# A change to a kernel

A Trainium2 kernel in raw Bass. Each change is traced through the code before it is run; then its result is given, and at the end why.

## The inputs

From the reference program:

~~~python
kernel_name = 'mk_cond_seq_d2_seqx_r8_5b48ae'
~~~

The reference program's inputs, by name, type and shape:

~~~text
x: float32 [32, 128, 128]
cond_1024: float32 [32, 128]
mask_BxSxSx11_ik0: int32 [32, 128, 128, 11]
L0_cond_W_mod: float32 [128, 768]
L0_cond_b_mod: float32 [768]
L0_cond_W_qkv: float32 [128, 3072]
L0_cond_W_out: float32 [1024, 128]
L0_cond_b_out: float32 [128]
L0_cond_W1: float32 [128, 512]
L0_cond_b1: float32 [512]
L0_cond_W2: float32 [512, 128]
L0_cond_b2: float32 [128]
L1_cond_W_self: float32 [128, 256]
L1_cond_b_self: float32 [128]
L1_cond_w_bias: float32 [11]
L1_cond_b_bias: float32 []
L1_cond_Wq: float32 [2, 128, 128]
L1_cond_bq: float32 [2, 128]
L1_cond_Wk: float32 [2, 128, 128]
L1_cond_bk: float32 [2, 128]
L1_cond_Wout: float32 [2, 16, 8, 128]
L1_cond_bout: float32 [2, 128]
~~~

## The kernel

This version passes the check below. Parts that the changes do not touch are left out, as marked.

~~~python
import numpy as np
import concourse.bass as bass
from concourse import mybir
from contextlib import ExitStack
B, T, D = 32, 128, 128
PAIRS = B // 2
HEADS, DH = 16, 64
INNER = HEADS * DH
CHUNKS = INNER // 128
MLP = 512
MCH = MLP // 128
EPS = 1e-5
QSCALE = DH ** -0.5
NG = 20
L = 11
GH, GD = 16, 8
GSCALE = float(GD) ** -0.5
# ... lines 18 to 23 stand in the diff
ALU = mybir.AluOpType
ACT = mybir.ActivationFunctionType
AX = mybir.AxisListType
class Kept:
    pass
class Programs:
    def __init__(self, sync=None, gpsimd=None, tensor=None, scalar=None, vector=None, **parts):
        self.sync, self.gpsimd, self.tensor, self.scalar, self.vector = sync, gpsimd, tensor, scalar, vector
        self.parts = parts
class Step:
    def __init__(self, half, par):
        self.half, self.par, self.n = half, par, half * 2 + par
def zero_wait(eng, s, value):
    if not isinstance(value, int) or value > 0:
        eng.wait_ge(s, value)
KEPT = 11
def setup_phase(nc, g, a, ctx):
    def sb(name, shape, dt=F32):
        return ctx.enter_context(nc.sbuf_tensor(name, shape, dt))
    def sem(name):
        return ctx.enter_context(nc.semaphore(name))
# ... lines 45 to 54 left out
    rows = sb("rows_sb", [B, ROWS, 128])
# ... lines 56 to 67 left out
    rows_stored = sem("rows_stored")
# ... lines 69 to 97 left out
        for dst, src in kept:
            sp.dma_start(dst, src).then_inc(g.kept_loaded, 16)
    def gpsimd(pool):
        pool.memset(g.ident[:], 0.0).then_inc(ident_steps, 1)
        pool.wait_ge(ident_steps, 1)
        pool.affine_select(out=g.ident[:], in_=g.ident[:], compare_op=ALU.not_equal, fill=1.0, base=0,
                           pattern=[[-1, 128]], channel_multiplier=1).then_inc(ident_steps, 1)
        small = [(b2T[:], a["b2T"]),
                 (b_gate[:], a["b_mod"][ROW_OF * 128:ROW_OF * 128 + 128].partition_broadcast(B)),
                 (b_out[:], a["b_out"].partition_broadcast(B))]
        for dst, src in small:
            pool.dma_start(dst, src).then_inc(small_loaded, 16)
# ... lines 110 to 116 stand in the diff
        for n in ORDER:
            act.wait_ge(wqkv_loaded[n], 16)
            cols = slice(n * SPLIT, (n + 1) * SPLIT)
# ... lines 120 to 157 left out
    def tensor(pe):
        pe.wait_ge(silu_steps, 3)
        pe.wait_ge(wmod_loaded, 16)
        for n, j in enumerate(COL_OF):
            last = pe.matmul(col_ps[:, n, :], w_mod[:, j, :], siluT[:], start=True, stop=True)
        last.then_inc(cols_ready, 1)
        pe.matmul(row_ps[:, 0, :], siluT[:], w_mod[:, ROW_OF, :], start=True, stop=True)
# ... lines 165 to 174 stand in the diff
        return ctx.enter_context(nc.semaphore(name))
    x_in = sb("x_in", [128, 2, D])
    gate = sb("gate_msa", [128, 2, D])
    gate_b = sb("gate_b_out", [128, 2, D])
    x_gb = sb("x_gb", [128, 2, D])
    stats = sb("ln_stats", [128, 2, 6])
    meanvar = sb("ln_meanvar", [128, 2, 2])
    rstd = sb("ln_rstd", [128, 2])
# ... lines 183 to 189 stand in the diff
    v = sb("v", [128, 2, INNER])
    neg_max = sb("neg_max", [128, 2, 8])
    p = sb("p", [128, 2, 8, T])
    p_sum = sb("p_sum", [128, 2, 8])
# ... lines 194 to 200 stand in the diff
    proj_ps = [g.bank[3][:, 512 * n:512 * n + 512] for n in range(2)]
    x_loaded = sem("x_loaded")
    residual_loaded = sem("residual_loaded")
    x1_stored = g.x1_stored
# ... lines 205 to 208 left out
    xhat_ready = sem("xhat_ready")
# ... lines 210 to 215 stand in the diff
    max_ready = sem("max_ready")
    exp_done = sem("exp_done")
    rsum_ready = sem("rsum_ready")
    p_ready = sem("p_ready")
    turn_full = [sem(f"turn_full{n}") for n in range(2)]
    turn_saved = [sem(f"turn_saved{n}") for n in range(2)]
    x1_ready = sem("x1_ready")
    V1, XT, OUT, QK0, QK1, V0 = ((0, 1), 2, 3, (4, 5, 6, 7), (8, 9, 11, 12), (10, 13))
    TASKS = 14
# ... lines 225 to 233 left out
        done = [(j, t) for j in range(-1, i + 1) for t in range(k % 2, TASKS, 2) if in_body(j, t)]
        return sum(1 for task in done if task <= (i, k))
    def wait_saved(eng, i, k):
        eng.wait_ge(proj_saved[k % 2], task_count(i, k))
    def wait_bank(eng, i, k):
        zero_wait(eng, proj_saved[k % 2], task_count(i, k) - 1)
    def more(i, k):
        return not isinstance(i, int) or 0 <= i + k < PAIRS
    def run_bodies(eng, body):
        body(0)
        with eng.Fori(1, PAIRS - 2) as i:
# ... lines 245 to 259 stand in the diff
        def rstd_of(i):
            pool.wait_ge(ln_stats_made, i * 4 + 4)
# ... lines 262 to 296 stand in the diff
            wait_bank(pe, i, XT)
            for b in range(2):
                last = pe.transpose(proj_ps[0][:, b * T:b * T + T], xhat[:, b, :], g.ident[:])
# ... lines 300 to 418 left out
        project_v(-1, V0[1], 0, 1)
# ... lines 420 to 425 stand in the diff
            act.wait_ge(proj_full[k % 2], task_count(i, k))
            act.activation(dst, proj_ps[k % 2], ACT.Copy).then_inc(proj_saved[k % 2], 1)
# ... lines 428 to 435 left out
        def exps(i, unit, first, count):
# ... lines 437 to 439 left out
            for m in range(first, first + count):
                j, e = m // 2, m % 2
                act.activation(p[:, par, m, :], s_ps[par][:, e, j, :], ACT.Exp,
                               bias=neg_max[:, par, 4 * e + j:4 * e + j + 1],
                               accum_out=p_sum[:, par, m:m + 1]).then_inc(exp_done, 1)
        def body(i):
            nxt = more(i, 1)
            save_turned(i, 0)
# ... lines 448 to 453 stand in the diff
            if nxt:
# ... lines 455 to 487 left out
    def vector(dve):
# ... lines 489 to 495 left out
        def ln_apply(i):
            dve.wait_ge(ln_rstd_made, i + 1)
            for b in range(2):
                dve.tensor_scalar(xhat[:, b, :], x_in[:, b, :], meanvar[:, b, 0:1], rstd[:, b:b + 1],
                                  ALU.subtract, ALU.mult).then_inc(xhat_ready, 1)
        def modulate(i):
            dve.tensor_copy(shsc[:], g.modT[:, bass.ds(i * 2 + 2, 2), 0:2]
                            if not isinstance(i, int) else g.modT[:, 2 * i + 2:2 * i + 4, 0:2]
# ... lines 504 to 533 stand in the diff
        def save_oT(i, unit):
            half, b = unit // 2, unit % 2
            dve.wait_ge(turn_full[0], i * 8 + (2 * unit + 2))
            dve.tensor_copy(oT[:, b, 4 * half:4 * half + 4, :].rearrange("p c t -> p (c t)"),
                            t_ps[0]).then_inc(turn_saved[0], 1)
        def residual(i):
# ... lines 540 to 567 stand in the diff
                dve.wait_ge(ln_stats_made, i * 4 + 10)
# ... lines 569 to 583 stand in the diff
        for n in range(2):
# ... lines 585 to 601 left out
        ln_aggregate()
# ... lines 603 to 614 stand in the diff
def step_from(s, k):
    return Step(s.half + (s.par + k) // 2, (s.par + k) % 2)
def more(s, k):
    return not isinstance(s.n, int) or 0 <= s.n + k < PAIRS
def ffn_phase(nc, g, ctx, graph):
    def sb(name, shape, dt=F32):
        return ctx.enter_context(nc.sbuf_tensor(name, shape, dt))
    def sem(name):
        return ctx.enter_context(nc.semaphore(name))
    def sems(name):
        return [sem(f"{name}{n}") for n in range(2)]
    x_in = sb("f_x_in", [128, 2, 2, D])
# ... lines 627 to 636 left out
    xT = sb("f_xT", [128, 2, T])
    xT_hi = sb("f_xT_hi", [128, 2 * T], F32R)
    xT_lo = sb("f_xT_lo", [128, 2 * T], F32R)
# ... lines 640 to 645 left out
    x_loaded, res_loaded = sems("f_x_loaded"), sems("f_res_loaded")
# ... lines 647 to 652 left out
    xhat_ready = sem("f_xhat_ready")
# ... lines 654 to 657 left out
    xT_split = sem("f_xT_split")
# ... lines 659 to 661 left out
    gated = sem("f_gated")
    turned_back = sem("f_turned_back")
    x2_ready = sem("f_x2_ready")
    def run_bodies(eng, body, start_graph):
        for n in range(-1, 4):
            body(Step(n // 2, n % 2))
        with eng.Fori(2, PAIRS // 2 - 2) as r:
            body(Step(r, 0))
            body(Step(r, 1))
        for n in range(PAIRS - 4, PAIRS + 2):
            if n == PAIRS and start_graph:
                start_graph(eng)
            body(Step(n // 2, n % 2))
    def sync(sp):
        def load_x(s):
            sp.dma_start(x_in[:, s.par], g.x1_p[s.n]).then_inc(x_loaded[s.par], 16)
        def body(s):
            if more(s, 4):
                sp.wait_ge(xhat_ready, step_from(s, 2).n * 2 + 2)
                load_x(step_from(s, 4))
# ... lines 682 to 688 stand in the diff
        def load_res(s):
            pool.dma_start(x_res[:, s.par], g.x1_p[s.n]).then_inc(res_loaded[s.par], 16)
        def rstd_of(s):
            pool.wait_ge(meanvar_made, s.n * 2 + 2)
            pool.tensor_tensor(rstd[:], meanvar[:, :, 1], ln_const[:, 0], ALU.add).then_inc(var_eps, 1)
# ... lines 694 to 698 left out
        def body(s):
            if more(s, 2):
                rstd_of(step_from(s, 2))
            if more(s, -2):
                store(step_from(s, -2))
                if more(s, 0):
                    load_res(s)
        if first:
# ... lines 707 to 709 left out
            body(Step(-1, 0))
# ... lines 711 to 717 stand in the diff
            zero_wait(pe, modulated, s.n)
# ... lines 719 to 743 left out
        def body(s):
            if more(s, 0):
                hidden(s, 0)
            if more(s, 1):
                turn(step_from(s, 1))
            if more(s, 0):
                hidden(s, 2)
            if more(s, -2):
                turn_back(step_from(s, -2))
            if more(s, -1):
                output(step_from(s, -1))
# ... lines 755 to 780 left out
        def body(s):
            if more(s, 0):
                gelu(s, 0)
            if more(s, 1):
                modulate(step_from(s, 1))
            if more(s, 0):
                gelu(s, 2)
            if more(s, -1):
                gate(step_from(s, -1))
        run_bodies(act, body, graph.parts["save_first"])
    def vector(dve, first=False):
# ... lines 792 to 799 left out
        def normalise(s):
            dve.wait_ge(rstd_made, s.n + 1)
            for b in range(2):
                dve.tensor_scalar(xhat[:, b, :], x_in[:, s.par, b, :], meanvar[:, b, 0:1], rstd[:, b:b + 1],
                                  ALU.subtract, ALU.mult).then_inc(xhat_ready, 1)
# ... lines 805 to 820 left out
        def body(s):
            if more(s, 2):
                moments(step_from(s, 2))
            if more(s, 1):
                copy_cols(mod_cols, step_from(s, 1), mod_cols_ready)
            if more(s, -1):
                copy_cols(gate_cols, step_from(s, -1), gate_cols_ready)
            if more(s, -2):
                residual(step_from(s, -2))
            if more(s, 1):
                split(step_from(s, 1))
            if more(s, 2):
                normalise(step_from(s, 2))
# ... lines 834 to 837 left out
    return Programs(sync=sync, gpsimd=gpsimd, tensor=tensor, scalar=scalar, vector=vector,
                    rstd_first=lambda pool: gpsimd(pool, True), normalise_first=lambda dve: vector(dve, True))
def graph_phase(nc, g, ctx):
    def sb(name, shape, dt=F32):
        return ctx.enter_context(nc.sbuf_tensor(name, shape, dt))
    def sem(name):
        return ctx.enter_context(nc.semaphore(name))
    def sems(name):
        return [sem(f"{name}{n}") for n in range(2)]
    HC = 128 // NG
    KC = HC * NG
# ... lines 849 to 871 stand in the diff
    self_nat = sb("g_self", [128, 2, 2, D])
    self_b = sb("g_self_b", [128, 2, 2, D])
    b_gsum = sb("g_b_sum", [128, D])
    xT = sb("g_xT", [128, 2 * T])
# ... lines 876 to 890 left out
    aff_ps = [g.bank[n][:].rearrange("p (d c) -> p d c", d=2)[:, :, 0:HM]
              .rearrange("p d (h m) -> p d h m", h=GH) for n in range(2)]
    out_ps = [g.bank[n][:, 0:2 * GH * GW].rearrange("p (d h v) -> p d h v", d=2, h=GH) for n in range(2)]
# ... lines 894 to 907 stand in the diff
    self_b_ready = sem("g_self_b_ready")
    kv6_ready = sem("g_kv6_ready")
    misc_full = sems("g_misc_full")
    misc_saved = sems("g_misc_saved")
# ... lines 912 to 916 left out
    exp_done = sem("g_exp_done")
    wT_full = sems("g_wT_full")
    wT_saved = sems("g_wT_saved")
    out_full = sem("g_out_full")
    r_sum_ready = sem("g_r_sum_ready")
    o_ready = sem("g_o_ready")
# ... lines 923 to 935 stand in the diff
        eng.wait_ge(misc_full[k % 2], task_count(s, k))
        return misc_ps[k % 2], misc_saved[k % 2]
    def wait_free(eng, s, k):
        zero_wait(eng, misc_saved[k % 2], task_count(s, k) - 1)
        return misc_ps[k % 2], misc_full[k % 2]
    def run_bodies(eng, body, start=-1):
        for n in range(start, 4):
            body(Step(n // 2, n % 2))
        with eng.Fori(2, PAIRS // 2 - 2) as r:
            body(Step(r, 0))
            body(Step(r, 1))
        for n in range(PAIRS - 4, PAIRS + 1):
# ... lines 948 to 955 stand in the diff
        steps = 1
        for c in range(GCH):
            heads = min(HC, GH - c * HC)
            part = v_mask[:, c * HC:c * HC + heads, :]
            for base, mult, step_h in ((0, 1, -NG), (NG - 1, -1, NG)):
# ... lines 961 to 963 left out
                steps += 1
# ... lines 965 to 976 stand in the diff
                dve.tensor_copy(v_block[:, n, b, :, :, GD],
                                v_mask[:, :, 0].unsqueeze(1).broadcast_to([KC, 2, GH]))
        dve.tensor_scalar(q_bias[:], g.gqk_b[:, 0:2], GSCALE, None, ALU.mult)
        dve.tensor_tensor(b_gsum[:], g.b_gout[:, 0:D], g.b_gout[:, D:2 * D], ALU.add).then_inc(consts_set, 1)
    def sync(sp):
        def load(s):
# ... lines 983 to 1001 stand in the diff
            sp.wait_ge(g.x2_stored[n], 16)
            load(Step(0, n))
        for n in range(2):
# ... lines 1005 to 1011 stand in the diff
            pool.tensor_tensor(k_block[:, s.par, b], g.blockmask[:].rearrange("p (h m) -> p h m", h=GH).unsqueeze(1)
                               .broadcast_to([128, 2, GH, NG]),
                               kT[:, :, b, :].unsqueeze(2).broadcast_to([128, 2, GH, NG]),
                               ALU.mult).then_inc(k_block_ready, 1)
        def sum_outputs(s):
            pool.wait_ge(o_ready, unit_count(s, 1))
            pool.tensor_tensor(o_sum[:], o[:, s.par, :, 0, :], o[:, s.par, :, 1, :],
                               ALU.add).then_inc(o_added, 1)
            pool.wait_ge(o_added, s.n * 2 + 1)
            pool.tensor_tensor(o_sum[:], o_sum[:], self_b[:, s.par], ALU.add).then_inc(o_added, 1)
        def add_output_bias(s):
            zero_wait(pool, o_added, s.n * 2 - 2)
# ... lines 1024 to 1033 stand in the diff
        def load_res(s):
            pool.dma_start(x_res[:, s.par], g.x2_p[s.n]).then_inc(res_loaded[s.par], 16)
        def body(s):
            if more(s, 1):
                block_keys(step_from(s, 1), 0)
                block_keys(step_from(s, 1), 1)
            if more(s, -1):
# ... lines 1041 to 1055 stand in the diff
            pool.wait_ge(g.x2_stored[n], 16)
            load_res(Step(0, n))
        run_bodies(pool, body, 0)
        for n in range(2):
            pool.wait_ge(y_stored[n], PAIRS // 2 * 16)
    def tensor(pe, first=False):
# ... lines 1062 to 1073 left out
        def turn_self(s):
            bank, full = wait_free(pe, s, SELFT)
            for b in range(2):
                last = pe.transpose(bank[:, b * T:b * T + T], self_nat[:, s.par, b, :], g.ident[:])
            last.then_inc(full, 1)
        def keys(s):
            wait_saved(pe, s, SELFT)
            bank, full = wait_free(pe, s, K)
# ... lines 1082 to 1095 stand in the diff
            for d in range(2):
                last = pe.matmul(bank[:, d * 2 * T:d * 2 * T + 2 * T], g.gqk_w[:, d, :],
                                 selfT[:].rearrange("p b t -> p (b t)"), start=True, stop=True)
            last.then_inc(full, 1)
        def values(s, b):
            pe.wait_ge(kv6_ready, s.n + 1)
            bank, full = wait_free(pe, s, V[b])
# ... lines 1103 to 1123 left out
        def weights_v(s, b):
            wait_saved(pe, s, V[b])
            for d in range(2):
                pe.wait_ge(wT_saved[d], unit_count(s, b))
                for c in range(GCH):
                    rows = min(KC, HM - c * KC)
                    heads = slice(c * HC, c * HC + rows // NG)
# ... lines 1131 to 1135 left out
        def body(s):
# ... lines 1137 to 1143 stand in the diff
            if nxt:
# ... lines 1145 to 1162 left out
        if first:
            turn_x(zero)
            self_features(zero)
            turn_self(zero)
            return
# ... lines 1168 to 1181 stand in the diff
        def save_selfT(s):
            src, saved = wait_full(act, s, SELFT)
            act.activation(selfT[:].rearrange("p b t -> p (b t)"), src[:, 0:2 * T], ACT.Copy).then_inc(saved, 1)
        def copy_keys(s):
            wait_saved(act, s, SELFT)
# ... lines 1187 to 1214 left out
        def body(s):
            here, nxt, second = more(s, 0), more(s, 1), more(s, 2)
            if nxt:
                save_k(step_from(s, 1))
            if here:
# ... lines 1220 to 1235 stand in the diff
                save_selfT(step_from(s, 2))
            if nxt:
# ... lines 1238 to 1245 stand in the diff
        run_bodies(act, body)
    def vector(dve, first=False):
        def sum_rows(s):
            dve.wait_ge(x_loaded[s.par], s.half * 16 + 16)
            dve.reduce_sum(row_sum[:], x_in[:, s.par], AX.X).then_inc(summed, 1)
# ... lines 1251 to 1253 left out
        def add_self_terms(s):
            dve.wait_ge(nonzero_ready, s.n + 1)
            dve.wait_ge(q_row_loaded[s.par], s.half * 16 + 16)
            for b in range(2):
                dve.scalar_tensor_tensor(out=self_add[:, b, :], in0=q_row[:, s.par, b, :],
                                         scalar=nonzero[:, b:b + 1], in1=g.b_self[:], op0=ALU.mult,
                                         op1=ALU.add).then_inc(self_add_ready, 1)
        def save_self(s):
            dve.wait_ge(self_add_ready, s.n * 2 + 2)
            zero_wait(dve, self_b_ready, s.n - 1)
# ... lines 1264 to 1284 stand in the diff
                              src[0:KC, 0:2 * GH * GD].rearrange("p (d h v) -> p d h v", d=2, h=GH),
# ... lines 1286 to 1295 stand in the diff
            dve.wait_ge(biased, unit_count(s, b))
            dve.reduce_max(by_head(w_max[:, b]), aff_ps[b], AX.X).then_inc(max_ready, 1)
# ... lines 1298 to 1300 left out
        def invert_sums(s, b):
            dve.wait_ge(out_full, unit_count(s, b))
            dve.reciprocal(r_sum[:, b], out_ps[b][:, :, :, GD]).then_inc(r_sum_ready, 1)
# ... lines 1304 to 1308 left out
        def finish(s):
# ... lines 1310 to 1312 left out
            flat = lambda t: t.rearrange("p b f -> p (b f)")
            dve.scalar_tensor_tensor(out=flat(y[:, s.par]), in0=flat(o_sum[:]), scalar=0.0,
                                     in1=flat(x_res[:, s.par]), op0=ALU.max, op1=ALU.add).then_inc(y_ready, 1)
        def body(s):
            here, nxt, second = more(s, 0), more(s, 1), more(s, 2)
# ... lines 1318 to 1326 stand in the diff
            if second:
# ... lines 1328 to 1345 left out
        if first:
# ... lines 1347 to 1349 left out
            save_self(zero)
            return
# ... lines 1352 to 1358 stand in the diff
        def sb(name, shape, dt=F32):
            return ctx.enter_context(nc.sbuf_tensor(name, shape, dt))
# ... lines 1361 to 1366 left out
        g.x_p, g.x1_p, g.x2_p, g.out_p = of_pairs(a["x"]), of_pairs(x1_d), of_pairs(x2_d), of_pairs(a["out"])
        g.rows_p = g.rows_d.rearrange("(i b) r f -> i b r f", b=2)
        g.adj = a["mask"]
        g.ident = sb("ident", [128, 128])
# ... lines 1371 to 1384 left out
        g.w_bias = sb("w_bias_sb", [128, L])
        g.b_bias = sb("b_bias_sb", [128, 1])
        g.blockmask = sb("blockmask", [128, GH * NG])
        g.kept_loaded = ctx.enter_context(nc.semaphore("kept_loaded"))
# ... lines 1389 to 1402 stand in the diff
                attention.sync(sp)
                ffn.sync(sp)
# ... lines 1405 to 1458 left out
~~~

## The check

Each version is built for the chip and then run in the instruction-level simulator with its race detector on. The run must end, and the outputs must be finite and agree with the reference within bounds. A version can fail by a data race, a semaphore race, a deadlock, NaN or inf, wrong values, a read of memory that it has not written, or a refusal by the build. The simulator fills memory that was never written with NaN and refuses most reads of bytes that still belong to an earlier tile.

## Change 1, to the kernel above

~~~diff
--- before.py
+++ after.py
@@ -18,6 +18,8 @@
 NEG = -9000000000000000.0
 ROWS = 3
 COLS = 6
+BM = 2 * NG
+ROWCH = B * NG // 128
 F32 = mybir.dt.float32
 F32R = mybir.dt.float32r
 I32 = mybir.dt.int32
@@ -110,7 +112,8 @@
     def store_rows(pool):
         pool.wait_ge(g.row_steps, ROWS)
         pool.dma_start(g.rows_d, rows[:]).then_inc(rows_stored, 16)
-        pool.wait_ge(rows_stored, 16)
+    def wait_rows(sp):
+        sp.wait_ge(rows_stored, 16)
     def scalar(act):
         act.wait_ge(cond_loaded, 16)
         act.activation(sigT[:], cT[:], ACT.Exp, scale=-1.0).then_inc(sig_exp, 1)
@@ -165,10 +168,88 @@
         pe.wait_ge(wself_loaded, 16)
         pe.matmul(row_ps[:, 1, :], cT[:], g.w_self[:, 1, :], start=True, stop=True).then_inc(rows_ready, 1)
         pe.wait_ge(ident_steps, 2)
-    return Programs(sync=sync, gpsimd=gpsimd, tensor=tensor, scalar=scalar, store_rows=store_rows,
+    return Programs(sync=sync, gpsimd=gpsimd, tensor=tensor, scalar=scalar, store_rows=store_rows, wait_rows=wait_rows,
                     make_silu=make_silu, save_columns=save_columns, save_rows=save_rows, split=split,
                     split_w1=split_w1)
-def attention_phase(nc, g, ctx, setup, ffn, graph):
+def edge_phase(nc, g, ctx):
+    def sem(name):
+        return ctx.enter_context(nc.semaphore(name))
+    TS = T // PAIRS
+    CELLS = BM + ROWCH * TS
+    raw = g.early[:, 0:CELLS * L].bitcast(I32).rearrange("p (r l) -> p r l", l=L)
+    val = g.early[:, CELLS * L:2 * CELLS * L].rearrange("p (r l) -> p r l", l=L)
+    off = g.early[:, 0:PAIRS * BM]
+    cells_loaded = sem("e_cells_loaded")
+    cells_cast = sem("e_cells_cast")
+    cells_summed = sem("e_cells_summed")
+    cells_weighted = sem("e_cells_weighted")
+    labels_summed = sem("e_labels_summed")
+    sums_turned = sem("e_sums_turned")
+    off_made = sem("e_off_made")
+    adj_p = g.adj.rearrange("(i b) t m l -> i b t m l", b=2)
+    MAIN = 16
+    REST = NG - MAIN
+    LOADS = 1 + ROWCH
+    def sums_of(i, which):
+        at = bass.ds(i * TS, TS) if not isinstance(i, int) else slice(i * TS, i * TS + TS)
+        return g.sums[:, which].rearrange("p (j t) -> p j t", j=CELLS // TS)[:, :, at]
+    def load(sp, i):
+        toks = bass.ds(i * TS, TS) if not isinstance(i, int) else slice(i * TS, i * TS + TS)
+        sp.dma_start(raw[:, 0:BM, :].rearrange("p r l -> p (r l)"),
+                     adj_p[i][:, :, 0:NG, :].rearrange("b t m l -> t b (m l)")).then_inc(cells_loaded, 16)
+        for c in range(ROWCH):
+            dst = raw[:, BM + c * TS:BM + c * TS + TS, :].rearrange("p t l -> p (t l)")
+            rows = g.adj[8 * c:8 * c + 8, 0:MAIN, toks, :] if c < 4 else g.adj[:, MAIN:NG, toks, :]
+            sp.dma_start(dst, rows.rearrange("b m t l -> b m (t l)")).then_inc(cells_loaded, 16)
+    def cast(act, i):
+        act.wait_ge(cells_loaded, i * (16 * LOADS) + 16 * LOADS)
+        zero_wait(act, labels_summed, i)
+        act.activation(val, raw, ACT.Copy).then_inc(cells_cast, 1)
+    def sum_cells(dve, i):
+        dve.wait_ge(cells_cast, i + 1)
+        dve.reduce_sum(sums_of(i, 0), val.rearrange("p (j k) l -> p j k l", k=TS), AX.X).then_inc(cells_summed, 1)
+    def weigh(pool, i):
+        pool.wait_ge(cells_summed, i + 1)
+        pool.tensor_tensor(val, val, g.w_bias[:].unsqueeze(1).broadcast_to([128, CELLS, L]),
+                           ALU.mult).then_inc(cells_weighted, 1)
+    def sum_labels(dve, i):
+        dve.wait_ge(cells_weighted, i + 1)
+        dve.reduce_sum(sums_of(i, 1), val.rearrange("p (j k) l -> p j k l", k=TS), AX.X).then_inc(labels_summed, 1)
+    def wait_raw_free(sp, i):
+        sp.wait_ge(cells_cast, i)
+    def turn_sums(pe):
+        pe.wait_ge(labels_summed, PAIRS)
+        for which in range(2):
+            for c in range(ROWCH):
+                last = pe.transpose(g.bank[which][:, c * T:c * T + T],
+                                    g.sums[:, which, PAIRS * BM + c * T:PAIRS * BM + c * T + T], g.ident[:])
+        last.then_inc(sums_turned, 1)
+    def make_bias(dve):
+        first = slice(0, PAIRS * BM)
+        by_row = lambda t, m: t.rearrange("p (r m) -> p r m", m=m)
+        from_rows = lambda bank: [(by_row(bank[:, 0:4 * T], MAIN), slice(0, MAIN)),
+                                  (by_row(bank[:, 4 * T:5 * T], REST), slice(MAIN, NG))]
+        dve.tensor_scalar(off, g.sums[:, 0, first], 0.0, NEG, ALU.is_le, ALU.mult).then_inc(off_made, 1)
+        dve.wait_ge(off_made, 1)
+        dve.scalar_tensor_tensor(out=off, in0=g.sums[:, 1, first], scalar=g.b_bias[:], in1=off,
+                                 op0=ALU.add, op1=ALU.add).then_inc(off_made, 1)
+        dve.wait_ge(off_made, 2)
+        dve.tensor_copy(g.sums[:, 0, first].rearrange("p (i j k) -> p i j k", i=PAIRS, k=TS),
+                        off.rearrange("p (j i k) -> p i j k", i=PAIRS, k=TS)).then_inc(g.edges_made, 1)
+        dve.wait_ge(g.edges_made, 1)
+        dve.wait_ge(sums_turned, 1)
+        for src, at in from_rows(g.bank[0]):
+            last = dve.tensor_scalar(by_row(off, NG)[:, :, at], src, 0.0, NEG, ALU.is_le, ALU.mult)
+        last.then_inc(off_made, 1)
+        dve.wait_ge(off_made, 3)
+        for src, at in from_rows(g.bank[1]):
+            last = dve.scalar_tensor_tensor(out=by_row(g.sums[:, 1, first], NG)[:, :, at], in0=src,
+                                            scalar=g.b_bias[:], in1=by_row(off, NG)[:, :, at], op0=ALU.add,
+                                            op1=ALU.add)
+        last.then_inc(g.edges_made, 1)
+    return Programs(load=load, wait_raw_free=wait_raw_free, cast=cast, sum_cells=sum_cells, weigh=weigh, sum_labels=sum_labels,
+                    turn_sums=turn_sums, make_bias=make_bias)
+def attention_phase(nc, g, ctx, setup, ffn, graph, edges):
     def sb(name, shape, dt=F32):
         return ctx.enter_context(nc.sbuf_tensor(name, shape, dt))
     def sem(name):
@@ -183,7 +264,6 @@
     ln_const = sb("ln_const", [128, 2, 2])
     xhat = sb("xhat", [128, 2, D])
     shsc = sb("shift_scale", [128, 2, 2])
-    xT = sb("xT_mod", [128, 2, T])
     xT_hi = sb("xT_hi", [128, 2 * T], F32R)
     xT_lo = sb("xT_lo", [128, 2 * T], F32R)
     qk = g.wide[:].rearrange("p (c w b t) -> p c w b t", c=CHUNKS, w=2, b=2)
@@ -194,7 +274,6 @@
     p_rsum = sb("p_rsum", [128, 2, 8])
     pT = sb("pT", [128, 8, T])
     oT = sb("oT", [128, 2, CHUNKS, T])
-    gated = sb("gated", [128, 2, D])
     x1 = sb("x1", [128, 2, D])
     s_ps = [g.bank[n][:].rearrange("p (e j k) -> p e j k", e=2, j=4) for n in range(2)]
     t_ps = [g.bank[2][:, 512 * n:512 * n + 512] for n in range(2)]
@@ -210,6 +289,7 @@
     x_gb_ready = sem("x_gb_ready")
     shsc_ready = sem("shsc_ready")
     xT_split = sem("xT_split")
+    gated = sem("gated")
     proj_full = [sem(f"proj_full{n}") for n in range(2)]
     proj_saved = [sem(f"proj_saved{n}") for n in range(2)]
     scores_ready = sem("scores_ready")
@@ -245,15 +325,34 @@
             body(i)
         body(PAIRS - 2)
         body(PAIRS - 1)
+    def load_x(eng, i):
+        eng.dma_start(x_in[:], g.x_p[i]).then_inc(x_loaded, 16)
+    def load_residual(eng, i):
+        for dst, src in ((x_gb, g.x_p[i]), (gate, g.rows_p[i][:, 0, :].partition_broadcast(128)),
+                         (gate_b, g.rows_p[i][:, 1, :].partition_broadcast(128))):
+            eng.dma_start(dst[:], src).then_inc(residual_loaded, 16)
     def sync(sp):
+        def body(i):
+            if more(i, 2):
+                sp.wait_ge(xhat_ready, i * 2 + 4)
+                load_x(sp, i + 2)
+            if more(i, -1):
+                wait_saved(sp, i, OUT)
+                sp.dma_start(g.x1_p[i - 1], x1[:]).then_inc(x1_stored, 16)
+                load_residual(sp, i)
+            if more(i, 1):
+                edges.parts["wait_raw_free"](sp, i + 1)
+                edges.parts["load"](sp, i + 1)
+        load_x(sp, 0)
         setup.sync(sp)
+        sp.wait_ge(xhat_ready, 2)
+        load_x(sp, 1)
+        setup.parts["wait_rows"](sp)
+        load_residual(sp, 0)
+        sp.wait_ge(g.split_ready, 6)
+        edges.parts["load"](sp, 0)
+        run_bodies(sp, body)
     def gpsimd(pool):
-        def load_x(i):
-            pool.dma_start(x_in[:], g.x_p[i]).then_inc(x_loaded, 16)
-        def load_residual(i):
-            for dst, src in ((x_gb, g.x_p[i]), (gate, g.rows_p[i][:, 0, :].partition_broadcast(128)),
-                             (gate_b, g.rows_p[i][:, 1, :].partition_broadcast(128))):
-                pool.dma_start(dst[:], src).then_inc(residual_loaded, 16)
         def add_bias(i):
             pool.wait_ge(residual_loaded, i * 48 + 48)
             pool.tensor_tensor(x_gb[:], x_gb[:], gate_b[:], ALU.add).then_inc(x_gb_ready, 1)
@@ -262,35 +361,41 @@
             pool.tensor_tensor(rstd[:], meanvar[:, :, 1], ln_const[:, 0], ALU.add).then_inc(ln_var_eps, 1)
             pool.wait_ge(ln_var_eps, i + 1)
             pool.tensor_tensor(rstd[:], rstd[:], ln_const[:, 1], ALU.pow).then_inc(ln_rstd_made, 1)
+        def normalise(i, unit):
+            par = unit % 2
+            pool.wait_ge(rsum_ready, i * 4 + (unit + 1))
+            for grp in range(2):
+                heads = slice(4 * grp, 4 * grp + 4)
+                pool.tensor_tensor(p[:, par, heads, :], p[:, par, heads, :],
+                                   p_rsum[:, par, heads].unsqueeze(2).broadcast_to([128, 4, T]),
+                                   ALU.mult).then_inc(p_ready, 1)
         def body(i):
-            if more(i, 2):
-                pool.wait_ge(xhat_ready, i * 2 + 4)
-                load_x(i + 2)
+            normalise(i, 1)
+            edges.parts["weigh"](pool, i)
+            normalise(i, 2)
             if more(i, -1):
-                pool.wait_ge(x1_ready, i)
-                pool.dma_start(g.x1_p[i - 1], x1[:]).then_inc(x1_stored, 16)
-                load_residual(i)
                 pool.wait_ge(x1_stored, i * 16)
                 add_bias(i)
+            normalise(i, 3)
             if more(i, 2):
                 rstd_of(i + 2)
-        load_x(0)
+            if more(i, 1):
+                normalise(i, 4)
         setup.gpsimd(pool)
         pool.memset(ln_const[:, 0], EPS).then_inc(ln_const_set, 1)
         pool.memset(ln_const[:, 1], -0.5).then_inc(ln_const_set, 1)
         pool.wait_ge(ln_const_set, 2)
         rstd_of(0)
-        pool.wait_ge(xhat_ready, 2)
-        load_x(1)
         rstd_of(1)
         setup.parts["store_rows"](pool)
-        load_residual(0)
         add_bias(0)
+        normalise(0, 0)
+        pool.wait_ge(g.kept_loaded, KEPT * 16)
         run_bodies(pool, body)
         graph.parts["mask_values"](pool)
         ffn.parts["rstd_first"](pool)
-        pool.wait_ge(x1_ready, PAIRS)
-        pool.dma_start(g.x1_p[PAIRS - 1], x1[:]).then_inc(x1_stored, 16)
+        wait_saved(pool, PAIRS, OUT)
+        pool.dma_start(g.x1_p[PAIRS - 1], x1[:]).then_inc(g.x1_last_stored, 16)
     def tensor(pe):
         def turn_x(i):
             pe.wait_ge(xhat_ready, i * 2 + 4)
@@ -420,6 +525,7 @@
         pe.wait_ge(g.kept_loaded, KEPT * 16)
         pe.wait_ge(g.split_ready, 7)
         run_bodies(pe, body)
+        edges.parts["turn_sums"](pe)
         project_out(PAIRS)
     def scalar(act):
         def save(i, k, dst):
@@ -448,6 +554,7 @@
             save_v(i, V1[0], 1, 0)
             save_v(i, V1[1], 1, 1)
             exps(i, 2, 0, 8)
+            edges.parts["cast"](act, i)
             if nxt:
                 save_qk(i, QK0[0])
             save_turned(i, 1)
@@ -504,30 +611,24 @@
                             ).then_inc(shsc_ready, 1)
             dve.wait_ge(shsc_ready, i + 2)
             dve.wait_ge(proj_full[0], task_count(i, XT))
-            for b in range(2):
-                last = dve.tensor_scalar(xT[:, b, :], proj_ps[0][:, b * T:b * T + T], shsc[:, b, 1:2],
+            xT = proj_ps[0][:, 0:2 * T]
+            for b in range(2):
+                last = dve.tensor_scalar(xT[:, b * T:b * T + T], xT[:, b * T:b * T + T], shsc[:, b, 1:2],
                                          shsc[:, b, 0:1], ALU.mult, ALU.add)
             last.then_inc(proj_saved[0], 1)
-            flat = xT[:].rearrange("p b t -> p (b t)")
             wait_saved(dve, i, XT)
-            dve.tensor_copy(xT_hi[:], flat).then_inc(xT_split, 1)
+            dve.tensor_copy(xT_hi[:], xT).then_inc(xT_split, 1)
             dve.wait_ge(xT_split, i * 2 + 3)
-            dve.tensor_tensor(xT_lo[:], flat, xT_hi[:].bitcast(F32), ALU.subtract).then_inc(xT_split, 1)
+            dve.tensor_tensor(xT_lo[:], xT, xT_hi[:].bitcast(F32), ALU.subtract).then_inc(xT_split, 1)
         def row_max(i, unit):
             par = unit % 2
             dve.wait_ge(scores_ready, i * 4 + (unit + 1))
             dve.tensor_reduce(out=neg_max[:, par, :].rearrange("p (e j) -> p e j", e=2), in_=s_ps[par],
                               op=ALU.max, axis=AX.X, negate=True).then_inc(max_ready, 1)
-        def normalise(i, unit, grp):
+        def invert_sums(i, unit):
             par = unit % 2
-            if grp == 0:
-                dve.wait_ge(exp_done, i * 32 + (8 * unit + 8))
-                dve.reciprocal(p_rsum[:, par, :], p_sum[:, par, :]).then_inc(rsum_ready, 1)
-                dve.wait_ge(rsum_ready, i * 4 + (unit + 1))
-            for m in range(4 * grp, 4 * grp + 4):
-                last = dve.tensor_scalar(p[:, par, m, :], p[:, par, m, :], p_rsum[:, par, m:m + 1],
-                                         None, ALU.mult)
-            last.then_inc(p_ready, 1)
+            dve.wait_ge(exp_done, i * 32 + (8 * unit + 8))
+            dve.reciprocal(p_rsum[:, par, :], p_sum[:, par, :]).then_inc(rsum_ready, 1)
         def save_turned(i, unit):
             dve.wait_ge(turn_full[0], i * 8 + (2 * unit + 1))
             dve.tensor_copy(pT[:, 0:4, :].rearrange("p m t -> p (m t)"), t_ps[0]).then_inc(turn_saved[0], 1)
@@ -540,28 +641,29 @@
             flat = lambda t: t[:].rearrange("p b f -> p (b f)")
             dve.wait_ge(x_gb_ready, i)
             dve.wait_ge(proj_full[1], task_count(i, OUT))
-            dve.tensor_tensor(flat(gated), proj_ps[1][:, 0:2 * D], flat(gate),
-                              ALU.mult).then_inc(proj_saved[1], 1)
-            wait_saved(dve, i, OUT)
-            dve.tensor_tensor(flat(x1), flat(gated), flat(x_gb), ALU.add).then_inc(x1_ready, 1)
+            out = proj_ps[1][:, 0:2 * D]
+            dve.tensor_tensor(out, out, flat(gate), ALU.mult).then_inc(gated, 1)
+            dve.wait_ge(gated, i)
+            dve.tensor_tensor(flat(x1), out, flat(x_gb), ALU.add).then_inc(proj_saved[1], 1)
         def body(i):
             nxt, second_next = more(i, 1), more(i, 2)
             row_max(i, 2)
+            invert_sums(i, 1)
             save_turned(i, 0)
-            normalise(i, 1, 0)
             if nxt:
                 modulate(i)
-            normalise(i, 1, 1)
+            edges.parts["sum_cells"](dve, i)
             if more(i, -1):
                 residual(i)
             save_oT(i, 0)
+            invert_sums(i, 2)
             row_max(i, 3)
             save_turned(i, 1)
-            normalise(i, 2, 0)
-            normalise(i, 2, 1)
+            edges.parts["sum_labels"](dve, i)
             save_oT(i, 1)
             if second_next:
                 ln_moments(i + 2)
+            invert_sums(i, 3)
             if nxt:
                 row_max(i, 4)
             if second_next:
@@ -569,15 +671,11 @@
             save_turned(i, 2)
             if second_next:
                 ln_aggregate()
-            normalise(i, 3, 0)
-            normalise(i, 3, 1)
             save_oT(i, 2)
             if nxt:
                 row_max(i, 5)
+                invert_sums(i, 4)
             save_turned(i, 3)
-            if nxt:
-                normalise(i, 4, 0)
-                normalise(i, 4, 1)
             if second_next:
                 ln_apply(i + 2)
             save_oT(i, 3)
@@ -603,12 +701,12 @@
         part["split"](dve, 5)
         part["split_w1"](dve)
         row_max(0, 0)
-        normalise(0, 0, 0)
         ln_apply(1)
         row_max(0, 1)
-        normalise(0, 0, 1)
+        invert_sums(0, 0)
         run_bodies(dve, body)
         ffn.parts["normalise_first"](dve)
+        edges.parts["make_bias"](dve)
         graph.parts["set_constants"](dve)
         residual(PAIRS)
     return Programs(sync=sync, gpsimd=gpsimd, tensor=tensor, scalar=scalar, vector=vector)
@@ -682,7 +780,8 @@
         sp.wait_ge(g.x1_stored, 2 * 16)
         load_x(Step(0, 0))
         load_x(Step(0, 1))
-        sp.wait_ge(g.x1_stored, PAIRS * 16)
+        sp.wait_ge(g.x1_stored, (PAIRS - 1) * 16)
+        sp.wait_ge(g.x1_last_stored, 16)
         body(Step(-1, 0))
         run_bodies(sp, body, None)
     def gpsimd(pool, first=False):
@@ -711,7 +810,7 @@
             return
         load_res(Step(0, 0))
         load_res(Step(0, 1))
-        run_bodies(pool, body, graph.parts["weigh_first"])
+        run_bodies(pool, body, None)
     def tensor(pe):
         def turn(s):
             pe.wait_ge(xhat_ready, s.n * 2 + 2)
@@ -849,23 +948,9 @@
     GCH = -(-GH // HC)
     HM = GH * NG
     GW = GD + 1
-    BM = 2 * NG
     x_in = sb("g_x_in", [128, 2, 2, D])
     x_res = sb("g_x_res", [128, 2, 2, D])
     q_row = sb("g_q_row", [128, 2, 2, D])
-    a0_raw = sb("g_a0_raw", [128, 2, 2, NG * L], I32)
-    ODD = 64
-    EROWS = ODD + BM
-    LP = (L + 1) // 2
-    a1_raw = g.early[0:EROWS, 0:2 * T * L].bitcast(I32).rearrange("p (n c) -> p n c", n=2)
-    a1_f = sb("g_a1_f", [EROWS, T * L])
-    label_sum = sb("g_label_sum", [EROWS, LP, 2, BM])
-    a0_f = sb("g_a0_f", [128, BM, L])
-    a0_w = sb("g_a0_w", [128, BM, L])
-    cond = sb("g_cond", [128, BM])
-    label = sb("g_label", [128, BM])
-    off = sb("g_off", [128, 2, BM])
-    bias = sb("g_bias", [128, 2, 2, 2, NG])
     row_sum = sb("g_row_sum", [128, 2])
     nonzero = sb("g_nonzero", [128, 2])
     self_add = sb("g_self_add", [128, 2, D])
@@ -894,14 +979,7 @@
     wT_ps = [g.bank[2][:, 512 * n:512 * n + GCH * T] for n in range(2)]
     misc_ps = [g.bank[3][:, 512 * (1 - n):512 * (1 - n) + 512] for n in range(2)]
     x_loaded, res_loaded, q_row_loaded = sems("g_x_loaded"), sems("g_res_loaded"), sems("g_q_row_loaded")
-    a0_loaded, a1_loaded = sems("g_a0_loaded"), sems("g_a1_loaded")
     y_stored = sems("g_y_stored")
-    a0_cast = sem("g_a0_cast")
-    a1_cast = sem("g_a1_cast")
-    weighted = sem("g_weighted")
-    adj_summed = sem("g_adj_summed")
-    off_ready = sem("g_off_ready")
-    bias_ready = sem("g_bias_ready")
     summed = sem("g_summed")
     nonzero_ready = sem("g_nonzero_ready")
     self_add_ready = sem("g_self_add_ready")
@@ -923,13 +1001,11 @@
     o_added = sem("g_o_added")
     y_ready = sem("g_y_ready")
     consts_set = sem("g_consts_set")
-    label_sum_cleared = sem("g_label_sum_cleared")
     mask_steps = sem("g_mask_steps")
-    K, ADJ, Q, XT, V, SELF, SELFT = (0, 1, 2, 3, (4, 6), 5, 7)
-    TASKS = 8
-    AHEAD = {K: 1, ADJ: 1, Q: 1, XT: 2, V[0]: 1, V[1]: 1, SELF: 2, SELFT: 2}
+    K, XT, Q, SELF, V, SELFT = (0, 1, 2, 3, (4, 6), 5)
+    PER_PAIR = (4, 3)
     def task_count(s, k):
-        return (s.n - AHEAD[k] + 1) * (TASKS // 2) + k // 2 + (1 if k % 2 == 0 else 4)
+        return s.n * PER_PAIR[k % 2] + (k // 2 + 1)
     def wait_saved(eng, s, k):
         eng.wait_ge(misc_saved[k % 2], task_count(s, k))
     def wait_full(eng, s, k):
@@ -948,8 +1024,10 @@
             body(Step(n // 2, n % 2))
     def unit_count(s, b):
         return s.n * 2 + (b + 1)
-    adj_p = g.adj.rearrange("(i b) t m l -> i b t m l", b=2)
     zero = Step(0, 0)
+    def bias_at(s, b):
+        at = s.n * BM + b * NG
+        return slice(at, at + NG) if isinstance(s.n, int) else bass.ds(at, NG)
     def mask_values(pool):
         pool.memset(v_mask[:], 1.0).then_inc(mask_steps, 1)
         pool.wait_ge(mask_steps, 1)
@@ -965,12 +1043,7 @@
                 pool.wait_ge(mask_steps, steps)
     def set_constants(dve):
         dve.wait_ge(g.kept_loaded, KEPT * 16)
-        dve.memset(label_sum[:], 0.0).then_inc(label_sum_cleared, 1)
-        dve.wait_ge(label_sum_cleared, 1)
-        for j in range(L):
-            at = slice(j % 2 * ODD, j % 2 * ODD + BM)
-            dve.tensor_scalar(label_sum[at, j // 2, 0], g.ident[at, at], g.w_bias[at, j:j + 1], None, ALU.mult)
-            dve.tensor_copy(label_sum[at, j // 2, 1], g.ident[at, at])
+        dve.wait_ge(g.edges_made, 2)
         dve.wait_ge(mask_steps, 1 + 2 * GCH)
         for n in range(2):
             for b in range(2):
@@ -983,19 +1056,9 @@
             sp.dma_start(x_in[:, s.par], g.x2_p[s.n]).then_inc(x_loaded[s.par], 16)
             sp.dma_start(q_row[:, s.par],
                          g.rows_p[s.n][:, 2, :].partition_broadcast(128)).then_inc(q_row_loaded[s.par], 16)
-            for b in range(2):
-                rows = adj_p[s.n][b, 0:NG].rearrange("m t l -> m (t l)")
-                sp.dma_start(a1_raw[b * NG:b * NG + NG, s.par], rows).then_inc(a1_loaded[s.par], 16)
-                sp.dma_start(a1_raw[ODD + b * NG:ODD + b * NG + NG, s.par, 0:T * L - 1],
-                             rows[:, 1:T * L]).then_inc(a1_loaded[s.par], 16)
-            sp.dma_start(a0_raw[:, s.par],
-                         adj_p[s.n][:, :, 0:NG, :].rearrange("b t m l -> t b (m l)")
-                         ).then_inc(a0_loaded[s.par], 16)
         def body(s):
             if more(s, 4):
                 done = step_from(s, 2)
-                sp.wait_ge(a0_cast, done.n + 1)
-                sp.wait_ge(a1_cast, done.n + 1)
                 sp.wait_ge(self_add_ready, done.n * 2 + 2)
                 load(step_from(s, 4))
         for n in range(2):
@@ -1005,7 +1068,7 @@
             sp.wait_ge(g.x2_stored[n], PAIRS // 2 * 16)
         body(Step(-1, 0))
         run_bodies(sp, body)
-    def gpsimd(pool, first=False):
+    def gpsimd(pool):
         def block_keys(s, b):
             if b == 0:
                 wait_saved(pool, s, K)
@@ -1024,10 +1087,6 @@
             wait_saved(pool, s, SELF)
             pool.tensor_tensor(self_b[:, s.par], self_nat[:, s.par],
                                b_gsum[:].unsqueeze(1).broadcast_to([128, 2, D]), ALU.add).then_inc(self_b_ready, 1)
-        def weigh_labels(s):
-            pool.wait_ge(a0_cast, s.n + 1)
-            pool.tensor_tensor(a0_w[:], a0_f[:], g.w_bias[:].unsqueeze(1).broadcast_to([128, BM, L]),
-                               ALU.mult).then_inc(weighted, 1)
         def store(s):
             pool.wait_ge(y_ready, s.n + 1)
             pool.dma_start(g.out_p[s.n], y[:, s.par]).then_inc(y_stored[s.par], 16)
@@ -1041,15 +1100,10 @@
                 sum_outputs(step_from(s, -1))
             if more(s, 1):
                 add_output_bias(step_from(s, 1))
-            if more(s, 2):
-                weigh_labels(step_from(s, 2))
             if more(s, -1):
                 store(step_from(s, -1))
                 if more(s, 1):
                     load_res(step_from(s, 1))
-        if first:
-            weigh_labels(zero)
-            return
         pool.wait_ge(consts_set, 1)
         body(Step(-1, 1))
         for n in range(2):
@@ -1082,14 +1136,6 @@
             for d in range(2):
                 last = pe.matmul(bank[:, d * BM:d * BM + BM], g.gqk_w[:, 2 + d, :],
                                  selfT[:, :, 0:NG], start=True, stop=True)
-            last.then_inc(full, 1)
-        def sum_edges(s):
-            pe.wait_ge(a1_cast, s.n + 1)
-            bank, full = wait_free(pe, s, ADJ)
-            by_label = a1_f[:].rearrange("p (t l) -> p t l", l=L)
-            for j in range(LP):
-                last = pe.matmul(bank[:, 0:2 * BM], by_label[:, :, 2 * j],
-                                 label_sum[:, j].rearrange("p w r -> p (w r)"), start=(j == 0), stop=(j == LP - 1))
             last.then_inc(full, 1)
         def queries(s):
             bank, full = wait_free(pe, s, Q)
@@ -1137,7 +1183,6 @@
             here, nxt, second = more(s, 0), more(s, 1), more(s, 2)
             if nxt:
                 keys(step_from(s, 1))
-                sum_edges(step_from(s, 1))
             if here:
                 turn_w(s, 0)
                 affinity(s, 1)
@@ -1168,14 +1213,6 @@
         pe.wait_ge(consts_set, 1)
         run_bodies(pe, body)
     def scalar(act, first=False):
-        def cast_queries(s):
-            zero_wait(act, adj_summed, s.n * 2)
-            act.wait_ge(a0_loaded[s.par], s.half * 16 + 16)
-            act.activation(a0_f[:].rearrange("p r l -> p (r l)"), a0_raw[:, s.par].rearrange("p b c -> p (b c)"),
-                           ACT.Copy).then_inc(a0_cast, 1)
-        def cast_keys(s):
-            act.wait_ge(a1_loaded[s.par], s.half * 64 + 64)
-            act.activation(a1_f[:], a1_raw[:, s.par], ACT.Copy).then_inc(a1_cast, 1)
         def save_xT(s):
             src, saved = wait_full(act, s, XT)
             act.activation(xT[:], src[:, 0:2 * T], ACT.Copy).then_inc(saved, 1)
@@ -1220,16 +1257,12 @@
                 save_wT(s, 0)
             if nxt:
                 copy_keys(step_from(s, 1))
-            if second:
-                cast_queries(step_from(s, 2))
             if nxt:
                 save_q(step_from(s, 1))
             if second:
                 save_xT(step_from(s, 2))
             if here:
                 weights(s, 1)
-            if second:
-                cast_keys(step_from(s, 2))
             if here:
                 save_wT(s, 1)
             if second:
@@ -1238,8 +1271,6 @@
                 weights(step_from(s, 1), 0)
         if first:
             save_xT(zero)
-            cast_keys(zero)
-            cast_queries(zero)
             save_selfT(zero)
             return
         act.wait_ge(consts_set, 1)
@@ -1264,21 +1295,6 @@
             src, saved = wait_full(dve, s, SELF)
             dve.tensor_tensor(self_nat[:, s.par], src[:, 0:2 * D].rearrange("p (b f) -> p b f", b=2), self_add[:],
                               ALU.add).then_inc(saved, 1)
-        def edge_sums(s):
-            dve.wait_ge(weighted, s.n + 1)
-            dve.reduce_sum(cond[:], a0_f[:], AX.X).then_inc(adj_summed, 1)
-            dve.reduce_sum(label[:], a0_w[:], AX.X).then_inc(adj_summed, 1)
-        def edge_bias(s):
-            dve.wait_ge(adj_summed, s.n * 2 + 1)
-            dve.tensor_scalar(off[:, 0], cond[:], 0.0, NEG, ALU.is_le, ALU.mult).then_inc(off_ready, 1)
-            src, saved = wait_full(dve, s, ADJ)
-            dve.tensor_scalar(off[:, 1], src[:, BM:2 * BM], 0.0, NEG, ALU.is_le, ALU.mult).then_inc(off_ready, 1)
-            dve.wait_ge(adj_summed, s.n * 2 + 2)
-            dve.wait_ge(off_ready, s.n * 2 + 2)
-            for d, sums in ((0, label[:]), (1, src[:, 0:BM])):
-                dve.scalar_tensor_tensor(out=bias[:, s.par, d].rearrange("p b m -> p (b m)"), in0=sums,
-                                         scalar=g.b_bias[:], in1=off[:, d], op0=ALU.add,
-                                         op1=ALU.add).then_inc(saved if d else bias_ready, 1)
         def save_v(s, b):
             src, saved = wait_full(dve, s, V[b])
             dve.tensor_tensor(v_block[:, s.par, b, :, :, 0:GD],
@@ -1286,10 +1302,9 @@
                               v_mask[:].unsqueeze(1).broadcast_to([KC, 2, GH, GD]), ALU.mult).then_inc(saved, 1)
         def add_bias(s, b):
             dve.wait_ge(aff_full, unit_count(s, b))
-            if b == 0:
-                wait_saved(dve, s, ADJ)
             dve.tensor_tensor(aff_ps[b], aff_ps[b],
-                              bias[:, s.par, :, b, :].unsqueeze(2).broadcast_to([128, 2, GH, NG]),
+                              g.sums[:, :, bias_at(s, b)].unsqueeze(2)
+                              .broadcast_to([128, 2, GH, NG]),
                               ALU.add).then_inc(biased, 1)
         def shift_scores(s, b):
             by_head = lambda t: t.rearrange("p (d h) -> p d h", d=2)
@@ -1318,9 +1333,6 @@
             if more(s, -1):
                 invert_sums(step_from(s, -1), 1)
                 save_out(step_from(s, -1), 1)
-            if nxt:
-                edge_sums(step_from(s, 1))
-                edge_bias(step_from(s, 1))
             if here:
                 add_bias(s, 1)
                 shift_scores(s, 1)
@@ -1352,7 +1364,7 @@
         run_bodies(dve, body)
     return Programs(sync=sync, gpsimd=gpsimd, tensor=tensor, scalar=scalar, vector=vector, mask_values=mask_values,
                     set_constants=set_constants,
-                    weigh_first=lambda pool: gpsimd(pool, True), turn_first=lambda pe: tensor(pe, True),
+                    turn_first=lambda pe: tensor(pe, True),
                     save_first=lambda act: scalar(act, True), self_first=lambda dve: vector(dve, True))
 def build(nc, a):
     with ExitStack() as ctx:
@@ -1389,14 +1401,18 @@
         g.row_steps = ctx.enter_context(nc.semaphore("row_steps"))
         g.split_ready = ctx.enter_context(nc.semaphore("split_ready"))
         g.x1_stored = ctx.enter_context(nc.semaphore("x1_stored"))
+        g.x1_last_stored = ctx.enter_context(nc.semaphore("x1_last_stored"))
         g.x2_stored = [ctx.enter_context(nc.semaphore(f"x2_stored{n}")) for n in range(2)]
         g.early = sb("early", [128, 3 * INNER])
+        g.sums = sb("edge_sums", [128, 2, PAIRS * BM + ROWCH * T])
+        g.edges_made = ctx.enter_context(nc.semaphore("edges_made"))
         g.wide = sb("wide", [128, CHUNKS * 2 * 2 * T])
         g.bank = [ctx.enter_context(nc.psum_tensor(f"banks{n}", [128, 1024], F32)) for n in range(4)]
         setup = setup_phase(nc, g, a, ctx)
+        edges = edge_phase(nc, g, ctx)
         graph = graph_phase(nc, g, ctx)
         ffn = ffn_phase(nc, g, ctx, graph)
-        attention = attention_phase(nc, g, ctx, setup, ffn, graph)
+        attention = attention_phase(nc, g, ctx, setup, ffn, graph, edges)
         with nc.Block() as block:
             @block.sync
             def _(sp):
~~~

### Trace

1. Hunks in order.
 - Constants: `BM` = 40, `ROWCH` = 32·20/128 = 5.
 - Setup: the `rows_stored` wait moves from Pool to SP.
 - `edge_phase`: new code on `g.early`, `g.sums`, banks 0 and 1, and seven semaphores.
 - Attention: `xT` and `gated` now live in PSUM `proj_ps`. The `x` and residual loads and the `x1` stores of pairs 0..14 move to SP. Softmax normalisation moves to Pool.
 - Pair 15's store gets `x1_last_stored`.
 - FFN: SP waits on both stores, and Pool passes `None` for `start_graph`.
 - Graph: all per-pair edge work goes, the ring tables are renumbered, and two SP waits are dropped. `add_bias` reads `g.sums`.
 - `build`: new allocations.

2. Edge shapes. `TS` = 8 and `CELLS` = 40 + 5·8 = 80, so `raw` is columns 0..879 of `early`, `val` is 880..1759 and `off` is 0..639. All fit in 3072. `sums_of` views 1280 columns as 10 blocks of 128 and takes `i*8 .. i*8+8`. The reduction `[128,10,8,11]` gives `[128,10,8]`, which matches. Blocks 0..4 sit in order (j i k); the copy in `make_bias` turns them into i·40 + j·8 + k, the order that `bias_at` expects. Blocks 5..9 turn into bank columns c·128 + p, where p is (b−8c)·16+m for c<4 and b·4+(m−16) for c=4. The views by 16 and by 4 put them at b·20+m. The values agree with direction 1 of the old `bias`.

3. Is a `raw` or `val` slot reused early? `load(i+1)` is issued after `cells_cast` ≥ i+1. `cast(i)` waits for 96·(i+1) and `labels_summed` ≥ i. Trip 0: 96, 0. Trip 7: 768, 7. Trip 15: 1536, 15. No later load can fill an earlier count, because the cast stands between. `weigh` waits for `cells_summed`, and `sum_labels` for `cells_weighted`. The chain is closed. The setup readers of `early` are covered by `sp.wait_ge(g.split_ready, 6)` as far as printed; the splits themselves are left out.

4. Does the chain deadlock? DVE reaches `sum_cells(i)` after `row_max(i,2)`, `invert_sums(i,1)` and `save_turned(i,0)`. ACT's `cast(i)` stands after `exps(i,2,0,8)`, whose maxima exist by then. Pool does `normalise(i,1)` before `weigh`, so PE can turn unit 1, and DVE's `save_turned(i,1)` precedes `sum_labels`. `normalise(i,2)` needs `invert_sums(i,2)`, which DVE reaches after `sum_cells` without needing that Pool result. No printed cycle appears.

5. Can `p_rsum` be overwritten while Pool reads it? The reciprocal of unit u+2 waits for its exponentials, which write `p[par]`, and that can be free only after PE turned unit u, hence after `p_ready`. The guard before `exps` is left out, but `p` itself requires it. `p_ready` still rises by two per unit.

6. PSUM in place. `modulate` increments `proj_saved[0]` and then still reads `xT` for the hi and lo copies. The next even task after XT=2 is 4, a QK projection, which consumes `xT_hi` and `xT_lo`. Its `xT_split` wait is left out; data flow calls for both parts before it. The subtract has one PSUM input and fp32 writes to PSUM are allowed, so the Trainium skill's PSUM page is satisfied. `residual` now increments `proj_saved[1]` only after `x1` is written. `gated` counts 1..16.

7. `x1` stores: SP bodies 1..15 make 15 increments of 16, so `(PAIRS - 1) * 16` = 240 is met, and the sixteenth uses its own semaphore. `residual(i+1)` overwrites `x1` after `x_gb_ready`, where `add_bias(i)` waited `x1_stored` ≥ 16i. FFN Pool's `load_res` of pair 15 comes after `rstd_of(15)`, which depends on SP's load after `x1_last_stored`. Closed.

8. `make_bias` and banks. `turn_sums` overwrites banks 0 and 1 after the score readers: unit 3's turn on PE follows `exp_done`. `b_bias` is reached after PE's `kept_loaded` wait, transitively. FFN `hidden` needs `split`, which DVE runs after `make_bias` and its own `edges_made` wait of 2. Which bank FFN `turn` writes is left out.

9. Rings. Even: K, Q, V, V count 1..4, 5..8, ending at 64. Odd: XT, SELF, SELFT count 1..3, ending at 48. `wait_free` is one less. Each saver increments once. The counts agree with the order PE uses.

10. SP's graph body: the lines `sp.wait_ge(a0_cast, done.n + 1)` and `sp.wait_ge(a1_cast, done.n + 1)` go, leaving `sp.wait_ge(self_add_ready, done.n * 2 + 2)` before `load(step_from(s, 4))`. That load rewrites `x_in[:, s.par]` and `q_row`. Who else reads `x_in`? DVE's `sum_rows` does; PE's `turn_x` must, since `save_xT` copies its result and `x_in` is the input that holds x2 for it (its body is left out). Did the dropped waits order that read? In the old ACT body `save_xT(step_from(s, 2))` stood before `cast_keys(step_from(s, 2))`, so `a1_cast` of pair n meant that the turn of pair n had finished.

11. Does `self_add_ready` replace it? `add_self_terms(n)` waits for `nonzero_ready` and `q_row_loaded`; the first comes from `sum_rows`, which waits for `x_loaded`. PE is not in that chain. Pair 0 is covered: `turn_first` ran inside FFN and SP waited for the last `x2_stored`. Pair 1: SP body n=−1 waits for `self_add_ready` ≥ 4, then loads pair 3 into slot 1. DVE's body(−1) has no `more(s,-1)` or `here` work, and its first PE-dependent part, `edge_bias` with its ADJ wait, is removed. PE must pass `consts_set`, `keys(0)` and ACT's copies before `turn_x(1)`. Nothing printed holds the load behind that transpose.

12. A middle pair, n=7, s=5: before the `if second:` block DVE has waited for `affinity(5,1)`, which PE issues near the start of its body. The single `self_add` buffer orders only `save_self(6)`, hence `turn_x(6)`. The place of `add_self_terms` among the left-out DVE lines could lie behind a wait on later PE work, which would restore the order; that is not shown.

13. Space and legality: about 18 KB per partition leaves and 10240 bytes arrive; semaphores fall by about one. Pool operands are all SBUF. The DMAs pair `[128,440]` with `[128,2,220]`, and `[128,88]` with `[8,16,88]` for c<4 and with `[32,4,88]` for c=4. Element counts agree; the Trainium skill does not say whether shapes must.

14. Weighing: the edge arithmetic, counts and PSUM reuse close. The open fault is the reload of `x_in` against `turn_x`, formerly ordered through `a1_cast`. On the printed lines a data race between SP's DMA write and PE's read is the likelier first failure, with a pass possible if the unseen DVE order covers it.

Verdict before the run: it fails with a data race (chance of passing: 46 in 100).

### Result

The version passed the check.

## Why change 1 passed

A near version deadlocked:

~~~text
DeadlockException: Deadlock detected!
simulate(): machine quiescent with 21 timeline(s) still parked — deadlock:
  core 0 I-1276: parked on SemWait { wait: SyncWait { sync_type: semaphore, id: 204, ant_name: Some("proj_saved1"), wait_mode: sem_ge_reg, wait_value: None, wait_reg: Some("PE_tmp_1179") }, receive_overhead_ns: 29 }
  core 0 I-3089: parked on SemWait { wait: SyncWait { sync_type: semaphore, id: 202, ant_name: Some("proj_full1"), wait_mode: sem_ge_reg, wait_value: None, wait_reg: Some("Activation_tmp_3054") }, receive_overhead_ns: 8 }
[cut]
~~~

From that version to this one:

~~~diff
--- before.py
+++ after.py
@@ -338,5 +338,5 @@
                 load_x(sp, i + 2)
             if more(i, -1):
-                sp.wait_ge(x1_ready, i)
+                wait_saved(sp, i, OUT)
                 sp.dma_start(g.x1_p[i - 1], x1[:]).then_inc(x1_stored, 16)
                 load_residual(sp, i)
@@ -395,5 +395,5 @@
         graph.parts["mask_values"](pool)
         ffn.parts["rstd_first"](pool)
-        pool.wait_ge(x1_ready, PAIRS)
+        wait_saved(pool, PAIRS, OUT)
         pool.dma_start(g.x1_p[PAIRS - 1], x1[:]).then_inc(g.x1_last_stored, 16)
     def tensor(pe):
@@ -645,5 +645,5 @@
             dve.tensor_tensor(out, out, flat(gate), ALU.mult).then_inc(gated, 1)
             dve.wait_ge(gated, i)
-            dve.tensor_tensor(flat(x1), out, flat(x_gb), ALU.add).then_inc(x1_ready, 1)
+            dve.tensor_tensor(flat(x1), out, flat(x_gb), ALU.add).then_inc(proj_saved[1], 1)
         def body(i):
             nxt, second_next = more(i, 1), more(i, 2)
~~~

The risky place is the in-place `residual`. The product now stays in `proj_ps[1]`, and the multiply signals `gated`, where the old code signalled `proj_saved[1]` at that point. Every odd task must still add one to `proj_saved[1]`, because `task_count` counts OUT (task 3) and `wait_bank` holds PE until the count less one is reached. The line that keeps this is the add's `.then_inc(proj_saved[1], 1)`.

The near version gave that add `.then_inc(x1_ready, 1)`, so neither DVE instruction paid for OUT. Its message has I-1276 parked on `proj_saved1` with a `PE_tmp` register and I-3089 on `proj_full1` with an `Activation_tmp` register: PE likely waits for the bank in the loop, and ACT for the task PE never issues.

The increment is also late enough: the add is the last reader of the bank and the writer of `x1`. One count therefore frees the bank and tells SP, and Pool for the last pair, through `wait_saved(..., OUT)`, that `x1` may be stored. A later increment cannot stand in for it, since the next odd task needs this one first. The rule, one increment per counted task, comes from the code.

The trace in hindsight. Steps 10 to 12 raised a race of the `x_in` reload against `turn_x`, and step 14 made it the forecast. The race detector reported none, so the passing version does not show that fault in this run; the simulator settles nothing about the chip. The lines that place `add_self_terms` and `turn_x` in the graph's loop bodies are not printed. Step 12 itself named an order that could cover the reload, so ranking it above a pass was a weighing without evidence.

Step 6 did quote the move ("increments `proj_saved[1]` only after `x1` is written") but recounted only `gated`. Step 9 recounted the graph's rings and not attention's. `task_count`, `wait_bank` and the two DVE instructions in `residual` show that OUT must yield exactly one `proj_saved[1]` increment, and that it does. Step 7's store counts, step 9's 64 and 48, and step 13's 10240 bytes and one semaphore fewer recount correctly.

To carry over. When an intermediate moves in place into a PSUM bank whose release is counted per task, check that exactly one instruction of that task still makes the release increment, and that it is the last reader of the bank or that another wait holds the bank's next writer behind the later readers, as the two reads of `xT` after the increment in `modulate` need.
